# S4 state-space convolution block with layer norms and gated recurrence

A Trainium2 kernel in Tile, and a series of changes to it. Each change is traced through the code, then its result is given.

A set-up phase builds, from the S4 parameters, the powers of the transition matrix (`aps`, `at16`), the input vectors `bm16` and a 128-tap kernel `kh`, which it stores behind a stretch of zeros in the DRAM tile `kpad`. The convolution phase walks 16 groups of 32 channels: `load_taps` reads shifted windows of `kpad` into `t0`, TensorE adds the in-chunk product and the carried state `x` in PSUM with fp16 high and low halves, and ScalarE applies Gelu on the way to `y_d`. The last phase loads `y_d` through `yload`, normalises, adds the residual, transposes, and runs a gated scan over the eight batch entries before `head` writes the output. Pools with a fixed number of slots per tag hold the tiles, and the framework derives every wait from the recorded reads and writes.

## The inputs

The reference program's inputs, by name, type and shape:

~~~text
L0_attn_r: float32 [8, 2048, 512]
L0_attn_B_re: float32 [64]
L0_attn_B_im: float32 [64]
L0_attn_C_re: float32 [512, 64]
L0_attn_C_im: float32 [512, 64]
L0_attn_P_re: float32 [64]
L0_attn_P_im: float32 [64]
L0_attn_Q_re: float32 [64]
L0_attn_Q_im: float32 [64]
L0_attn_diag_re: float32 [64]
L0_attn_diag_im: float32 [64]
L0_attn_step: float32 [1]
L0_attn_D: float32 [1]
L0_ffn_wf: float32 [512, 512]
L0_ffn_uf: float32 [512, 512]
L0_ffn_bf: float32 [512]
L0_ffn_wi: float32 [512, 512]
L0_ffn_ui: float32 [512, 512]
L0_ffn_bi: float32 [512]
L0_ffn_wc: float32 [512, 512]
L0_ffn_uc: float32 [512, 512]
L0_ffn_bc: float32 [512]
L0_ffn_wo: float32 [512, 512]
L0_ffn_uo: float32 [512, 512]
L0_ffn_bo: float32 [512]
L0_ffn_in_c: float32 [512]
~~~

## The kernel

This version passes the check below.

~~~python
import math
from contextlib import ExitStack
import numpy as np
import concourse.bass as bass
import concourse.tile as tile
from concourse import mybir
from concourse._compat import with_exitstack
F16 = mybir.dt.float16
F32 = mybir.dt.float32
I32 = mybir.dt.int32
AF = mybir.ActivationFunctionType
ALU = mybir.AluOpType
AX = mybir.AxisListType
PSUM = bass.MemoryType.PSUM
DRAM = bass.MemoryType.DRAM
P = 128
L = 2048
H = 512
NB = 8
NS = 64
NJ = L // P
G = 32
NG = H // G
GB = G * NB
HS = 16
EPS = 1e-5
SC = 32.0
SW = 64.0
LEV = 7
TCKW = dict(schedule_with_timeline_sim=True)
KT = H // P
ND = (2, 2, 3, 3, 3, 3) + (5, 5) * 5
QRE, QIM, B1, B2, P1, P2, LRE, LIM, STEP, DD = range(10)
@with_exitstack
def s4_gated_block(ctx, tc, a, dbg=None):
    nc = tc.nc
    V, S, T, Q = nc.vector, nc.scalar, nc.tensor, nc.gpsimd
    dma = nc.sync.dma_start
    const = ctx.enter_context(tc.tile_pool(name="const", bufs=1))
    dram = ctx.enter_context(tc.tile_pool(name="dram", bufs=1, space=DRAM))
    kpad = dram.tile([2, H // HS, 2 * P, HS], F16, name="kpad")
    y_d = dram.tile([NJ, P, H // HS, NB, HS], F32, name="y_d")
    x1_d = dram.tile([NJ, P, NB, H], F32, name="x1_d")
    cst = const.tile([P, 2 * P + 3 * NJ + 2], F32, name="cst")
    dma(out=cst, in_=a["consts"])
    ident = cst[:, 0:P]
    jmat = cst[:, P : 2 * P]
    ccos = cst[:, 2 * P : 2 * P + NJ]
    csin = cst[:, 2 * P + NJ : 2 * P + 2 * NJ]
    cnco = cst[:, 2 * P + 2 * NJ : 2 * P + 3 * NJ]
    sg = cst[:, 2 * P + 3 * NJ : 2 * P + 3 * NJ + 1]
    nsg = cst[:, 2 * P + 3 * NJ + 1 : 2 * P + 3 * NJ + 2]
    kctx = ExitStack()
    kp = kctx.enter_context(tc.tile_pool(name="kp", bufs=1))
    pcol = kp.tile([P, 10], F32, name="pcol")
    dma(out=pcol, in_=a["pcol"])
    def col(i):
        return pcol[:, i : i + 1]
    at16 = kp.tile([P, 2, P], F16, name="at16")
    bm16 = kp.tile([P, 2, P], F16, name="bm16")
    aps = kp.tile([P, LEV + 1, 2, P], F16, name="aps")
    ch16 = kp.tile([P, 2, H], F16, name="ch16")
    unsc = const.tile([P, 1], F32, name="unsc")
    def split(hi, lo, src):
        S.activation(hi, src, AF.Copy)
        V.tensor_tensor(lo, src, hi, ALU.subtract)
    nhalf = const.tile([P, NB], F32, name="nhalf")
    V.memset(nhalf, -0.5)
    mu1 = kp.tile([P, NJ, NB], F32, name="mu1")
    rs1 = kp.tile([P, NJ, NB], F32, name="rs1")
    cb = kctx.enter_context(tc.tile_pool(name="cb", bufs=2))
    ectx, mctx, rctx, pctx = ExitStack(), ExitStack(), ExitStack(), ExitStack()
    ce = ectx.enter_context(tc.tile_pool(name="ce", bufs=1))
    cm = mctx.enter_context(tc.tile_pool(name="cm", bufs=1))
    cr = rctx.enter_context(tc.tile_pool(name="cr", bufs=2))
    xp = pctx.enter_context(tc.tile_pool(name="xs", bufs=2, side="right"))
    pm_ = kctx.enter_context(tc.tile_pool(name="pm", bufs=2, space=PSUM))
    with ExitStack() as sctx:
        sp = sctx.enter_context(tc.tile_pool(name="setup", bufs=1, side="right"))
        ps = sctx.enter_context(tc.tile_pool(name="setup_ps", bufs=2, space=PSUM))
        lamb = sp.tile([P, 2 * NS], F32, name="lamb")
        dma(out=lamb, in_=a["lamb"])
        prow = sp.tile([2, 3, 2, NS], F32, name="prow")
        dma(out=prow, in_=a["prow"])
        sg2 = sp.tile([2, 2], F32, name="sg2")
        dma(out=sg2, in_=a["sg2"])
        NQ = NJ
        dri = cb.tile([P, 2, NQ, NS], F32, name="dri", tag="m", bufs=4)
        ck = cb.tile([P, 3, H], F32, name="ck", tag="t0", bufs=3)
        craw, cs, kk = ck[:, 0], ck[:, 1], ck[:, 2]
        khz = cb.tile([P, 3, H], F16, name="khz", tag="t0", bufs=3)
        kh, zz = khz[:, 0:2], khz[:, 2]
        nc.scalar.dma_start(out=craw, in_=a["ct"])
        stc = sp.tile([P, 1], F32, name="stc")
        V.tensor_scalar(stc, col(STEP), 1e-6, None, ALU.max)
        hs = sp.tile([P, 1], F32, name="hs")
        V.tensor_scalar(hs, stc, 0.5, None, ALU.mult)
        rhs_ = sp.tile([P, 1], F32, name="rhs_")
        V.reciprocal(rhs_, hs)
        lre = lamb[:, None, 0:NS].to_broadcast([P, NQ, NS])
        lim = lamb[:, None, NS:].to_broadcast([P, NQ, NS])
        nco = cnco[:, :, None].to_broadcast([P, NQ, NS])
        sth = sp.tile([P, NQ], F32, name="sth")
        V.tensor_scalar(sth, csin, rhs_, None, ALU.mult)
        dre, dim = dri[:, 0], dri[:, 1]
        V.tensor_tensor(dim, nco, lim, ALU.mult)
        Q.tensor_tensor(dre, nco, lre, ALU.mult)
        V.tensor_tensor(dim, dim, sth[:, :, None].to_broadcast([P, NQ, NS]), ALU.add)
        dss = cb.tile([P, 2, NQ, NS], F32, name="dss", tag="m", bufs=4)
        dsq, dsr = dss[:, 0], dss[:, 1]
        S.activation(dsq, dim, AF.Square)
        S.activation(dsr, dre, AF.Square)
        V.tensor_tensor(dsq, dsq, dsr, ALU.add)
        V.reciprocal(dsq, dsq)
        dcat = cb.tile([P, NQ, 2, NS], F32, name="dcat", tag="m", bufs=4)
        Q.tensor_tensor(dcat[:, :, 0, :], dre, dsq, ALU.mult)
        V.tensor_tensor(dcat[:, :, 1, :], dim, dsq, ALU.mult)
        wc = sp.tile([P, 4], F32, name="wc")
        tw = sp.tile([P, 1], F32, name="tw")
        sb2 = sp.tile([P, 1], F32, name="sb2")
        for i, (x1, x2) in enumerate(((B1, B2), (P1, P2))):
            V.tensor_scalar(sb2, col(x2), col(QIM), sg, ALU.mult, ALU.mult)
            V.scalar_tensor_tensor(wc[:, 2 * i : 2 * i + 1], col(x1), col(QRE), sb2, ALU.mult, ALU.add)
            V.tensor_scalar(tw, col(x2), col(QRE), nsg, ALU.mult, ALU.mult)
            V.scalar_tensor_tensor(wc[:, 2 * i + 1 : 2 * i + 2], col(x1), col(QIM), tw, ALU.mult, ALU.add)
        dT = cb.tile([P, NQ, P], F32, name="dT", tag="m", bufs=4)
        for q in range(0, NQ, 4):
            ptr = ps.tile([P, 4, P], F32, name="ptr")
            for i in range(4):
                T.transpose(ptr[:, i, :], dcat[:, q + i].rearrange("p c n -> p (c n)"), ident)
            (S.copy if q % 8 else V.tensor_copy)(dT[:, q : q + 4, :], ptr)
        pk = ps.tile([P, NQ, 4], F32, name="pk", tag="ptr")
        for q in range(NQ):
            T.matmul(pk[:, q, :], lhsT=dT[:, q, :], rhs=wc, start=True, stop=True)
        pq = sp.tile([2, 2, 2, NS], F32, name="pq")
        V.tensor_scalar(pq[:, 0, 0, :], prow[:, 0, 0, :], sg2[:, 0:1], None, ALU.mult)
        V.tensor_scalar(pq[:, 1, 1, :], prow[:, 1, 1, :], sg2[:, 0:1], None, ALU.mult)
        V.tensor_copy(pq[:, 0, 1, :], prow[:, 0, 1, :])
        V.tensor_copy(pq[:, 1, 0, :], prow[:, 1, 0, :])
        one_m = sp.tile([2, 2, NS], F32, name="one_m")
        hneg = sp.tile([P, 1], F32, name="hneg")
        V.tensor_scalar(hneg, hs, -1.0, None, ALU.mult)
        V.tensor_scalar(one_m[:, 0, :], prow[:, 2, 0, :], hneg[0:2], 1.0, ALU.mult, ALU.add)
        V.tensor_scalar(one_m[:, 1, :], prow[:, 2, 1, :], hneg[0:2], None, ALU.mult)
        def cinv(out, z, n, tag):
            w = z.shape[-1]
            sq = sp.tile([n, 2, w], F32, name="sq" + tag)
            V.tensor_tensor(sq, z, z, ALU.mult)
            den = sp.tile([n, w], F32, name="den" + tag)
            V.tensor_tensor(den, sq[:, 0, :], sq[:, 1, :], ALU.add)
            V.reciprocal(den, den)
            V.tensor_tensor(out[:, 0, :], z[:, 0, :], den, ALU.mult)
            V.scalar_tensor_tensor(out[:, 1, :], z[:, 1, :], -1.0, den, ALU.mult, ALU.mult)
        def cmul(out, x, y, n, tag):
            w = x.shape[-1]
            t1 = sp.tile([n, 2, w], F32, name="t1" + tag, tag=f"t1_{n}_{w}")
            t2 = sp.tile([n, 2, w], F32, name="t2" + tag, tag=f"t2_{n}_{w}")
            V.tensor_tensor(t1, x, y, ALU.mult)
            V.tensor_tensor(out[:, 0, :], t1[:, 0, :], t1[:, 1, :], ALU.subtract)
            V.tensor_tensor(t2[:, 0, :], x[:, 0, :], y[:, 1, :], ALU.mult)
            V.tensor_tensor(t2[:, 1, :], x[:, 1, :], y[:, 0, :], ALU.mult)
            V.tensor_tensor(out[:, 1, :], t2[:, 0, :], t2[:, 1, :], ALU.add)
        dgr = sp.tile([2, 2, NS], F32, name="dgr")
        cinv(dgr, one_m, 2, "a")
        dgp = sp.tile([2, 2, NS], F32, name="dgp")
        cmul(dgp, dgr, pq[:, 0], 2, "b")
        bv = sp.tile([2, 2, NS], F32, name="bv")
        cmul(bv, dgr, pq[:, 1], 2, "c")
        qdp = sp.tile([2, 2, NS], F32, name="qdp")
        cmul(qdp, dgp, pq[:, 1], 2, "d")
        ssum = sp.tile([2, 2, 1], F32, name="ssum")
        V.tensor_reduce(ssum, qdp, AX.X, ALU.add)
        s1 = sp.tile([2, 2, 1], F32, name="s1")
        V.tensor_scalar(s1[:, 0, :], ssum[:, 0, :], hs[0:2], 1.0, ALU.mult, ALU.add)
        V.tensor_scalar(s1[:, 1, :], ssum[:, 1, :], hs[0:2], None, ALU.mult)
        s1i = sp.tile([2, 2, 1], F32, name="s1i")
        cinv(s1i, s1, 2, "e")
        V.tensor_scalar(s1i, s1i, stc[0:2], -1.0, ALU.mult, ALU.mult)
        av = sp.tile([2, 2, NS], F32, name="av")
        tav = sp.tile([2, 2, NS], F32, name="tav")
        V.tensor_scalar(tav[:, 0, :], dgp[:, 1, :], s1i[:, 1, :], None, ALU.mult)
        V.tensor_scalar(tav[:, 1, :], dgp[:, 0, :], s1i[:, 1, :], None, ALU.mult)
        V.scalar_tensor_tensor(av[:, 0, :], dgp[:, 0, :], s1i[:, 0, :], tav[:, 0, :], ALU.mult, ALU.subtract)
        V.scalar_tensor_tensor(av[:, 1, :], dgp[:, 1, :], s1i[:, 0, :], tav[:, 1, :], ALU.mult, ALU.add)
        V.tensor_scalar(bv[:, 1, :], bv[:, 1, :], -1.0, None, ALU.mult)
        omc = sp.tile([P, 2, 1], F32, name="omc")
        V.tensor_scalar(omc[:, 0, :], col(LRE), hneg, 1.0, ALU.mult, ALU.add)
        V.tensor_scalar(omc[:, 1, :], col(LIM), hneg, None, ALU.mult)
        dgc = sp.tile([P, 2, 1], F32, name="dgc")
        cinv(dgc, omc, P, "f")
        lc = sp.tile([P, 2, 1], F32, name="lc")
        V.tensor_scalar(lc[:, 0, :], col(LRE), stc, None, ALU.mult)
        V.tensor_scalar(lc[:, 1, :], col(LIM), stc, None, ALU.mult)
        dge = sp.tile([P, 2, 1], F32, name="dge")
        cmul(dge, dgc, lc, P, "g")
        ndge = sp.tile([P, 1], F32, name="ndge")
        V.tensor_scalar(ndge, dge[:, 1, :], -1.0, None, ALU.mult)
        def et(name):
            return sp.tile([P, P], F32, name=name, bufs=2)
        sq16 = cb.tile([P, 16, P], F32, name="sq16", tag="t0", bufs=3)
        e, etr, atr = et("e"), et("etr"), sq16[:, 0]
        atrs = [atr]
        pe = ps.tile([P, P], F32, name="pe")
        T.matmul(pe, lhsT=av.rearrange("p c n -> p (c n)"), rhs=bv.rearrange("p c n -> p (c n)"), start=True, stop=True)
        pt = ps.tile([P, P], F32, name="pt")
        T.matmul(pt, lhsT=bv.rearrange("p c n -> p (c n)"), rhs=av.rearrange("p c n -> p (c n)"), start=True, stop=True)
        V.scalar_tensor_tensor(e, ident, dge[:, 0, :], pe, ALU.mult, ALU.add)
        V.scalar_tensor_tensor(e, jmat, dge[:, 1, :], e, ALU.mult, ALU.add)
        V.scalar_tensor_tensor(etr, ident, dge[:, 0, :], pt, ALU.mult, ALU.add)
        V.scalar_tensor_tensor(etr, jmat, ndge, etr, ALU.mult, ALU.add)
        V.tensor_tensor(atr, etr, ident, ALU.add)
        def keep_a(lv, e):
            af = et("af")
            Q.tensor_tensor(af, e, ident, ALU.add)
            split(aps[:, lv, 0, :], aps[:, lv, 1, :], af)
        keep_a(0, e)
        for lv in range(1, LEV + 1):
            pe = ps.tile([P, P], F32, name="pe")
            T.matmul(pe, lhsT=atr, rhs=e, start=True, stop=True)
            pt = ps.tile([P, P], F32, name="pt")
            T.matmul(pt, lhsT=e, rhs=atr, start=True, stop=True)
            e2, etr2, atr2 = et("e"), et("etr"), sq16[:, lv]
            V.tensor_tensor(e2, pe, e, ALU.add)
            V.tensor_tensor(etr2, pt, etr, ALU.add)
            V.tensor_tensor(atr2, etr2, ident, ALU.add)
            e, etr, atr = e2, etr2, atr2
            atrs.append(atr)
            keep_a(lv, e)
        split(at16[:, 0, :], at16[:, 1, :], atr)
        kc = sp.tile([P, NQ, 4], F32, name="kc")
        V.tensor_tensor(kc, pk, ccos[:, :, None].to_broadcast([P, NQ, 4]), ALU.mult)
        kd = sp.tile([P, 2, NQ], F32, name="kd")
        V.tensor_scalar(kd[:, 0, :], kc[:, :, 2], 1.0, None, ALU.add)
        V.tensor_copy(kd[:, 1, :], kc[:, :, 3])
        kn = sp.tile([P, 2, NQ], F32, name="kn")
        V.tensor_copy(kn, kc[:, :, 0:2].rearrange("p q c -> p c q"))
        ki = sp.tile([P, 2, NQ], F32, name="ki")
        cinv(ki, kd, P, "h")
        kap = sp.tile([P, 2, NQ], F32, name="kap")
        cmul(kap, kn, ki, P, "i")
        e2i = sp.tile([P, 2, NQ], F32, name="e2i")
        V.tensor_copy(e2i, cst[:, 2 * P : 2 * P + 2 * NJ].rearrange("p (c q) -> p c q", c=2))
        ek = sp.tile([P, 2, NQ], F32, name="ek")
        cmul(ek, kap, e2i, P, "j")
        r8 = sp.tile([P, NQ, 8], F32, name="r8")
        V.tensor_copy(r8[:, :, 0:2].rearrange("p q c -> p c q"), e2i)
        V.tensor_copy(r8[:, :, 2:4].rearrange("p q c -> p c q"), ek)
        V.tensor_copy(r8[:, :, 4], csin)
        V.tensor_copy(r8[:, :, 5], cnco)
        V.tensor_copy(r8[:, :, 6], ek[:, 1, :])
        V.tensor_scalar(r8[:, :, 7], ek[:, 0, :], -1.0, None, ALU.mult)
        psum_s = ps.tile([8, 2 * NS], F32, name="psum_s", tag="ptr")
        for q in range(NQ):
            T.matmul(psum_s, lhsT=r8[:, q, :], rhs=dcat[:, q].rearrange("p c n -> p (c n)"), start=(q == 0), stop=(q == NQ - 1))
        s8 = sp.tile([8, 2, 2, NS], F32, name="s8")
        V.tensor_copy(s8, psum_s.rearrange("p (c n) -> p c n", c=2)[:, :, None, :].to_broadcast([8, 2, 2, NS]))
        psw = ps.tile([P, P], F32, name="pt")
        for c in range(2):
            T.matmul(psw[:, 0:4], lhsT=s8[:, c].rearrange("p d n -> p (d n)"), rhs=ident[0:8, 4 * c : 4 * c + 4], start=(c == 0), stop=(c == 1))
        cf = sp.tile([P, 4], F32, name="cf")
        V.tensor_scalar(cf[:, 0:1], col(B1), 1.0 / L, None, ALU.mult)
        V.tensor_scalar(cf[:, 1:2], col(B2), sg, 1.0 / L, ALU.mult, ALU.mult)
        V.tensor_scalar(cf[:, 2:3], col(P1), -1.0 / L, None, ALU.mult)
        V.tensor_scalar(cf[:, 3:4], col(P2), nsg, 1.0 / L, ALU.mult, ALU.mult)
        wprod = sp.tile([P, 4], F32, name="wprod")
        V.tensor_tensor(wprod, psw[:, 0:4], cf, ALU.mult)
        vv = sq16[:, LEV + 1]
        V.tensor_reduce(vv[:, 0:1], wprod, AX.X, ALU.add)
        for lv in range(LEV):
            n = 1 << lv
            pv = ps.tile([P, P], F32, name="pe")
            T.matmul(pv[:, 0:n], lhsT=atrs[lv], rhs=vv[:, 0:n], start=True, stop=True)
            V.tensor_copy(vv[:, n : 2 * n], pv[:, 0:n])
        mx = sp.tile([P, 2], F32, name="mx")
        V.tensor_reduce(mx[:, 0:1], vv, AX.X, ALU.max, apply_absolute_value=True)
        V.tensor_scalar(mx[:, 1:2], col(DD), -1.0, None, ALU.mult)
        V.tensor_tensor(mx[:, 1:2], mx[:, 1:2], col(DD), ALU.max)
        V.tensor_scalar(mx[:, 1:2], mx[:, 1:2], SC / 16384.0, None, ALU.mult)
        mxx = sp.tile([P, 1], F32, name="mxx")
        V.tensor_tensor(mxx, mx[:, 0:1], mx[:, 1:2], ALU.max)
        V.tensor_scalar(mxx, mxx, 1e-30, None, ALU.max)
        pm = ps.tile([P, P], F32, name="pt")
        T.transpose(pm[0:1, :], mxx, ident)
        mrow = sp.tile([1, P], F32, name="mrow")
        V.tensor_reduce(mrow[:, 0:1], pm[0:1, :], AX.X, ALU.max)
        orow = sp.tile([1, P], F32, name="orow")
        V.memset(orow, 1.0)
        pm2 = ps.tile([P, P], F32, name="pe")
        T.matmul(pm2[:, 0:1], lhsT=orow, rhs=mrow[:, 0:1], start=True, stop=True)
        mall = sp.tile([P, 1], F32, name="mall")
        V.tensor_copy(mall, pm2[:, 0:1])
        V.tensor_scalar(mall.bitcast(I32), mall.bitcast(I32), 0x7F800000, None, ALU.bitwise_and)
        svi = sp.tile([P, 1], I32, name="svi")
        V.tensor_scalar(svi, mall.bitcast(I32), -1.0, float(253 << 23), ALU.mult, ALU.add)
        sv = svi.bitcast(F32)
        V.tensor_scalar(unsc, mall, 2.0 / SC, None, ALU.mult)
        vs = sq16[:, LEV + 2]
        V.tensor_scalar(vs, vv, sv, None, ALU.mult)
        pb = ps.tile([P, P], F32, name="pt")
        T.transpose(pb, vs, ident)
        split(bm16[:, 0, :], bm16[:, 1, :], pb)
        V.tensor_scalar(cs, craw, nsg, SC, ALU.mult, ALU.mult)
        split(ch16[:, 0, :], ch16[:, 1, :], cs)
        pkk = ps.tile([P, H], F32, name="ptr")
        T.matmul(pkk, lhsT=vs, rhs=cs, start=True, stop=True)
        V.tensor_copy(kk, pkk)
        dsc = sp.tile([P, 1], F32, name="dsc")
        V.tensor_scalar(dsc, col(DD), sv, SC, ALU.mult, ALU.mult)
        V.tensor_scalar(kk[0:1, :], kk[0:1, :], dsc[0:1], None, ALU.add)
        split(kh[:, 0, :], kh[:, 1, :], kk)
        V.memset(zz, 0.0)
        for hl in range(2):
            dma(out=kpad[hl, :, 0 : P - 1].rearrange("g t h -> t g h"), in_=zz[0 : P - 1].rearrange("p (g h) -> p g h", h=HS))
            dma(out=kpad[hl, :, P - 1 : 2 * P - 1].rearrange("g t h -> t g h"), in_=kh[:, hl, :].rearrange("p (g h) -> p g h", h=HS))
    WORDER = (0, 1, 2, 4, 5, 6, 3, 7)
    wts, wls, wpool = {}, {}, {}
    def open_weights(n, bufs):
        wpool[n] = ctx.enter_context(tc.tile_pool(name=f"fw{n}", bufs=bufs, side="right", reuse_waits="tile"))
    def weight_load(w, k, n):
        wls[w, k] = wpool[n].tile([P, 2, H], F32, name="wl")
        d = dma(out=wls[w, k], in_=a["wt"][w, k : k + 2].rearrange("k p m -> p k m"))
        if w in WORDER[6:]:
            tc.keep_in_program_order(d)
    def weight_split(w, k, n):
        if w not in wts:
            i = WORDER.index(w)
            wts[w] = wpool[0 if i < 2 else 1 if i < 6 else 3].tile([P, 2, KT, H], F16, name=f"w{w}", bufs=1)
        hi, lo, wl = wts[w][:, 0, k : k + 2], wts[w][:, 1, k : k + 2], wls.pop((w, k))
        S.activation(hi, wl, AF.Copy, scale=SW)
        V.scalar_tensor_tensor(lo, wl, SW, hi, ALU.mult, ALU.subtract)
    def mm3(out, w, x, start=True, stop=True):
        T.matmul(out, lhsT=w(0), rhs=x(0), start=start, stop=False)
        T.matmul(out, lhsT=w(1), rhs=x(0), start=False, stop=False)
        T.matmul(out, lhsT=w(0), rhs=x(1), start=False, stop=stop)
    yrow = {}
    def yload(q, cj, tp, sl=slice(0, H // HS)):
        if (q, cj, tp) not in yrow:
            yrow[q, cj, tp] = FE.tile([P, H // HS, 2, HS], F32, name=f"y{cj}", bufs=1)
        dma(out=yrow[q, cj, tp][:, sl], in_=y_d[2 * q + cj, :, sl, 2 * tp : 2 * tp + 2])
    JQ = 8
    JP = 2
    MAN = {mybir.EngineType.PE, mybir.EngineType.Activation, mybir.EngineType.DVE, mybir.EngineType.Pool}
    with ExitStack() as cctx:
        px = cctx.enter_context(tc.tile_pool(name="px", bufs=3, space=PSUM, reuse_waits="tile"))
        py = cctx.enter_context(tc.tile_pool(name="py", bufs=3, space=PSUM, reuse_waits="tile"))
        us, xs_, ms, t0s, xgs, pxs, pys, ys = ({} for _ in range(8))
        def stats(j):
            HB, nd = NB // 2, ND[j]
            mv = xp.tile([P, NB, 2], F32, name="mv")
            sm = xp.tile([P, 3, NB], F32, name="sm")
            ve = xp.tile([P, NB], F32, name="ve")
            st = xp.tile([P, NB, 6], F32, name="st")
            xh = []
            for i in range(2):
                tag = ("y", "xg", "y", "xg", "u2")[(2 * j + i) % 5]
                xh.append((cr if tag == "xg" else ce if tag == "u2" else cb).tile([P, NG, HB, G], F32, name="xs", tag=tag, bufs=1 if tag == "u2" else 2))
                dma(out=xh[i], in_=a["xr"][j, :, :, i * HB : (i + 1) * HB])
            row = lambda b: xh[b // HB][:, :, b % HB, :]
            for b in range(nd):
                V.bn_stats(st[:, b, :], row(b))
                V.bn_aggr(mv[:, b, :], st[:, b, :])
            na = NB - nd
            for b in range(na):
                jk = xp.tile([P, NG, G], F16, name="jk", bufs=1)
                S.activation(jk, row(nd + b), AF.Copy, accum_out=sm[:, 0, b : b + 1])
            S.mul(sm[:, 1, 0:na], sm[:, 0, 0:na], -1.0 / H)
            for b in range(na):
                jk = xp.tile([P, NG, G], F16, name="jk", bufs=1)
                S.activation(jk, row(nd + b), AF.Square, bias=sm[:, 1, b : b + 1], accum_out=sm[:, 2, b : b + 1])
            Q.tensor_scalar(ve[:, 0:nd], mv[:, 0:nd, 1], EPS, None, ALU.add)
            Q.tensor_scalar(ve[:, nd:], sm[:, 2, 0:na], 1.0 / H, EPS, ALU.mult, ALU.add)
            Q.tensor_tensor(rs1[:, j, :], ve, nhalf, ALU.pow)
            Q.tensor_copy(mu1[:, j, 0:nd], mv[:, 0:nd, 0])
            Q.tensor_scalar(mu1[:, j, nd:], sm[:, 1, 0:na], -1.0, None, ALU.mult)
            xc = xp.tile([P, 2, NB, G], F32, name="xc")
            for i in range(2):
                bs = slice(i * HB, (i + 1) * HB)
                Q.tensor_tensor(xc[:, :, bs], xh[i][:, 0:2], mu1[:, None, j, bs, None].to_broadcast([P, 2, HB, G]), ALU.subtract)
            V.tensor_tensor(xc, xc, rs1[:, None, j, :, None].to_broadcast([P, 2, NB, G]), ALU.mult)
            for g in range(2):
                xv = xc[:, g].rearrange("p b h -> p h b")
                S.activation(us[g][:, j, 0], xv, AF.Copy)
                Q.tensor_tensor(us[g][:, j, 1], xv, us[g][:, j, 0], ALU.subtract)
        def load_x(g):
            us[g] = (cb, cr, ce)[g % 3].tile([P, NJ, 2, G, NB], F16, name="u", tag=f"u{g % 3}", bufs=1)
            for jq in range(NJ // JQ):
                xg = cr.tile([P, JQ, NB, G], F32, name="xg")
                dma(out=xg, in_=a["xr"][jq * JQ : (jq + 1) * JQ, :, g].rearrange("j p b h -> p j b h"))
                xgs[g, jq] = xg
        def norm_x(g, jp, part):
            if g not in us or not 0 <= jp < NJ // JP:
                return
            j0 = jp * JP
            js = slice(j0, j0 + JP)
            u, xg = us[g], xgs[g, j0 // JQ][:, j0 % JQ : j0 % JQ + JP]
            x3, xv = xg.rearrange("p j b h -> p (j b) h"), xg.rearrange("p j b h -> p j h b")
            bc = lambda m: m[:, js, :].rearrange("p j b -> p (j b)")[:, :, None].to_broadcast([P, JP * NB, G])
            if part == 0:
                Q.tensor_tensor(x3, x3, bc(mu1), ALU.subtract)
            elif part == 1:
                V.tensor_tensor(x3, x3, bc(rs1), ALU.mult)
            elif part == 2:
                S.activation(u[:, js, 0], xv, AF.Copy)
            else:
                Q.tensor_tensor(u[:, js, 1], xv, u[:, js, 0], ALU.subtract)
        def chain_in(g, j):
            if j == 0:
                xs_[g] = (ce, cb)[g % 2].tile([P, NJ - 1, 2, GB], F16, name="x", bufs=1)
            u = us[g].rearrange("p j i h b -> p j i (h b)")
            pxs[g, j] = px.tile([P, GB], F32, name="pxt")
            mm3(pxs[g, j], lambda i: bm16[:, i, :], lambda i: u[:, j, i, :], stop=(j == 0))
        def chain_step(g, j):
            x, pxt = xs_[g], pxs.pop((g, j))
            if j:
                mm3(pxt, lambda i: at16[:, i, :], lambda i: x[:, j - 1, i, :], start=False)
            split(x[:, j, 0, :], x[:, j, 1, :], pxt)
        def load_taps(g):
            for sl in (2 * g, 2 * g + 1):
                t0 = cb.tile([P, 2, P, HS], F16, name="t0", bufs=3)
                base = kpad[:, sl, 0:P, :]
                tap = bass.AP(base.tensor, base.offset, [[HS, P], [2 * P * H, 2], [1, P * HS]])
                dma(out=t0.rearrange("p i t h -> p i (t h)"), in_=tap)
                t0s[sl] = t0
                m = cb.tile([P, 2, P, HS], F16, name="m", bufs=4)
                Q.tensor_copy(m[:, :, 0:4, :], mb[:, :, :, sl * HS : (sl + 1) * HS])
                ms[sl] = m
        def tap_step(sl, lv, k):
            m, n = ms[sl], 1 << lv
            kw = min(n, 512 // HS)
            pmt = pm_.tile([P, 512], F32, name="pmt")
            pv = pmt[:, 0 : kw * HS]
            mm3(pv, lambda i: aps[:, lv, i, :], lambda i: m[:, i, k : k + kw, :].rearrange("p k h -> p (k h)"))
            split(m[:, 0, n + k : n + k + kw, :].rearrange("p k h -> p (k h)"),
                  m[:, 1, n + k : n + k + kw, :].rearrange("p k h -> p (k h)"), pv)
        def tap_steps(g):
            steps = [(lv, k) for lv in range(2, LEV) for k in range(0, 1 << lv, min(1 << lv, 512 // HS))]
            return [(sl, lv, k) for lv, k in steps for sl in (2 * g, 2 * g + 1)]
        def conv_mm(g, c):
            u, x = us[g], xs_[g]
            if c % 2 == 0:
                pys[g] = py.tile([P, 4, NJ * NB], F32, name="pyt")
            for hg in (2 * c, 2 * c + 1):
                sl, hm = 2 * g + hg // HS, hg % HS
                t0, m = t0s[sl], ms[sl]
                o = pys[g][:, hg % 4, :]
                mm3(o, lambda i: t0[:, i, :, hm], lambda i: u[:, :, i, hg, :], stop=False)
                mm3(o[:, NB:], lambda i: m[:, i, :, hm], lambda i: x[:, :, i, hg * NB : (hg + 1) * NB], start=False)
        def conv_out(g, c4):
            h4 = c4 * 4 % HS
            if h4 == 0:
                ys[g] = cb.tile([P, NJ * NB, HS], F32, name="y")
            y = ys[g]
            S.activation(y[:, :, h4 : h4 + 4].rearrange("p c h -> p h c"), pys[g], AF.Gelu, scale=unsc)
            if h4 == HS - 4:
                sl = (g * G + c4 * 4) // HS
                dma(out=y_d[:, :, sl].rearrange("j p b h -> p j (b h)"), in_=y.rearrange("p (j b) h -> p j (b h)", b=NB))
        def conv_last(g):
            u, x, JH = us[g], xs_[g], NJ // 2
            yt = {}
            for j0 in (0, JH):
                for sl in (2 * g, 2 * g + 1):
                    t0, m = t0s[sl], ms[sl]
                    if j0 == 0:
                        yt[sl] = cb.tile([P, 2, JH * NB, HS], F32, name="y")
                    y = yt[sl][:, j0 // JH]
                    for h8 in range(0, HS, 8):
                        pyt = py.tile([P, 8, JH * NB], F32, name="pyt")
                        for hm in range(h8, h8 + 8):
                            hg = sl % 2 * HS + hm
                            o, c = pyt[:, hm - h8], NB if j0 == 0 else 0
                            mm3(o, lambda i: t0[:, i, :, hm], lambda i: u[:, j0 : j0 + JH, i, hg, :], stop=False)
                            mm3(o[:, c:], lambda i: m[:, i, :, hm],
                                lambda i: x[:, max(j0 - 1, 0) : j0 + JH - 1, i, hg * NB : (hg + 1) * NB], start=False)
                        S.activation(y[:, :, h8 : h8 + 8].rearrange("p c h -> p h c"), pyt, AF.Gelu, scale=unsc)
                    d = dma(out=y_d[j0 : j0 + JH, :, sl].rearrange("j p b h -> p j (b h)"), in_=y.rearrange("p (j b) h -> p j (b h)", b=NB))
                if j0 == 0:
                    with tc.issue_after(d.ins):
                        for cj in range(2):
                            yload(0, cj, 0, slice(2 * g, 2 * g + 2))
        mb = cm.tile([P, 2, 4, H], F16, name="mb")
        for k in range(4):
            pmt = pm_.tile([P, 512], F32, name="pmt")
            lv, src = ((0, None), (0, 0), (1, 0), (1, 1))[k]
            mm3(pmt, lambda i: aps[:, lv, i, :], lambda i: ch16[:, i, :] if src is None else mb[:, i, src, :])
            split(mb[:, 0, k, :], mb[:, 1, k, :], pmt)
        for g in range(2):
            us[g] = (cb, cr, ce)[g % 3].tile([P, NJ, 2, G, NB], F16, name="u", tag=f"u{g % 3}", bufs=1)
        for j in range(NJ):
            stats(j)
            for g in range(2):
                if j < NJ - 1:
                    chain_in(g, j)
                    chain_step(g, j)
        for g in range(2):
            load_taps(g)
            for st_ in tap_steps(g):
                tap_step(*st_)
        pctx.close()
        wa = [(w, k, 0) for w in WORDER[:2] for k in (0, 2)]
        wb = [(w, k, i % 2) for i, (w, k) in enumerate((w, k) for w in WORDER[2:6] for k in (0, 2))]
        wjobs = {
            1: {4 * i: (wa[i - 1 : i] if i else [], wa[i : i + 1]) for i in range(4)},
            2: {1: (wa[3:], [])},
            NG - 2: {i + i // 2: ([], wb[i : i + 1]) for i in range(8)},
        }
        for i in range(8):
            wjobs[NG - 2].setdefault(i + i // 2 + 3, ([], []))[0].append(wb[i])
        for g in range(NG):
            nxt, nn = g + 1 < NG, g < NG - 2
            ahead = g > 0 and nxt
            if g == 1:
                open_weights(0, 1)
            if g == NG - 2:
                rctx.close()
                open_weights(1, 1)
            if not nxt:
                ectx.close()
                FR = ctx.enter_context(tc.tile_pool(name="fr", bufs=1, side="right", reuse_waits="tile"))
                fcol = FR.tile([P, 4, KT], F32, name="fcol")
                dma(out=fcol, in_=a["fcol"])
                bo = FR.tile([P, H], F32, name="bo")
                dma(out=bo, in_=a["bo"])
                for cj in range(2):
                    yload(0, cj, 0, slice(2 * g - 2, 2 * g))
            with tc.manual_schedule(engines=MAN):
                if ahead:
                    load_taps(g + 1)
                    if g == NG - 2:
                        mctx.close()
                        FE = ctx.enter_context(tc.tile_pool(name="fe", bufs=1, side="right", reuse_waits="tile"))
                        for cj in range(2):
                            yload(0, cj, 0, slice(0, 2 * g))
                    taps = tap_steps(g + 1)
                    chain_in(g + 1, 0)
                if nn:
                    load_x(g + 2)
                if not nxt:
                    conv_last(g)
                    continue
                for s_ in range(NJ):
                    if ahead and s_ < NJ - 1:
                        chain_step(g + 1, s_)
                    if s_ % 2 == 0 and s_:
                        conv_out(g, s_ // 2 - 1)
                    conv_mm(g, s_)
                    if ahead and 1 <= s_ <= 12:
                        tap_step(*taps[s_ - 1])
                    if ahead and s_ < NJ - 2:
                        chain_in(g + 1, s_ + 1)
                    k = s_ // 2
                    if nn:
                        for part, lag in ((0, 0), (2, 1)) if s_ % 2 == 0 else ((1, 0), (3, 1)):
                            norm_x(g + 2, k - lag, part)
                        if s_ == NJ - 1:
                            norm_x(g + 2, k, 2)
                            norm_x(g + 2, k, 3)
                    if g in wjobs:
                        for (w, kk_, n) in wjobs[g].get(s_, ((), ()))[0]:
                            weight_split(w, kk_, n)
                        for (w, kk_, n) in wjobs[g].get(s_, ((), ()))[1]:
                            weight_load(w, kk_, n)
                conv_out(g, NJ // 2 - 1)
    kctx.close()
    FT = ctx.enter_context(tc.tile_pool(name="ft", bufs=2, reuse_waits="tile"))
    FW2 = wpool[3] = ctx.enter_context(tc.tile_pool(name="fw3", bufs=1, reuse_waits="tile"))
    pz = ctx.enter_context(tc.tile_pool(name="pz", bufs=1, space=PSUM, reuse_waits="tile"))
    pg = ctx.enter_context(tc.tile_pool(name="pg", bufs=3, space=PSUM, reuse_waits="tile"))
    def lnstat(src, tag):
        n = len(src)
        st = FT.tile([P, n, 6], F32, name="st" + tag)
        mv = FT.tile([P, n, 2], F32, name="mv" + tag, bufs=4)
        for i, v in enumerate(src):
            V.bn_stats(st[:, i], v)
        for i in range(n):
            V.bn_aggr(mv[:, i], st[:, i])
        rs = FT.tile([P, n], F32, name="rs" + tag, bufs=4)
        V.tensor_scalar(rs, mv[:, :, 1], EPS, None, ALU.add)
        Q.tensor_tensor(rs, rs, nhalf[:, 0:n], ALU.pow)
        return [(mv[:, i, 0:1], rs[:, i : i + 1]) for i in range(n)]
    x1s, xts, xns, c16, cst_ = {}, {}, {}, {}, {}
    NQB = NJ // 2
    BP = 2 * P
    def prep(q, t, cjs=(0, 1)):
        for cj in cjs:
            if t % 2 == 0 and (q or t):
                yload(q, cj, t // 2)
        xv, yv = {}, {}
        for cj in cjs:
            r = FR.tile([P, H], F32, name=f"xr{cj}")
            dma(out=r, in_=a["r"][t, (2 * q + cj) * P : (2 * q + cj + 1) * P])
            xv[cj] = r.rearrange("p (g h) -> p g h", h=HS)
            yv[cj] = yrow[q, cj, t // 2][:, :, t % 2]
        for cj, (mu, rs) in zip(cjs, lnstat(yv.values(), "y")):
            x1 = x1s[q, t, cj] = FT.tile([P, H], F32, name="x1", bufs=4)
            x1v = x1.rearrange("p (g h) -> p g h", h=HS)
            V.tensor_scalar(x1v, yv[cj], mu, rs, ALU.subtract, ALU.mult)
            V.tensor_tensor(x1v, x1v, xv[cj], ALU.add)
            dma(out=x1_d[2 * q + cj, :, t], in_=x1)
    def norm(q, t, cjs=(0, 1)):
        x1 = [x1s.pop((q, t, cj)) for cj in cjs]
        for i, (mu, rs) in enumerate(lnstat(x1, "x")):
            xn = xns[q, t, cjs[i]] = FT.tile([P, H], F32, name="xn", bufs=4)
            V.tensor_scalar(xn, x1[i], mu, rs, ALU.subtract, ALU.mult)
    def turn(q, t, cjs=(0, 1)):
        if (q, t) not in xts:
            xts[q, t] = FT.tile([P, 2, KT, BP], F16, name="xt", bufs=11)
        xt = xts[q, t]
        for cj in cjs:
            xn = xns.pop((q, t, cj))
            pt = pz.tile([P, KT, P], F32, name="pt", tag="pz" if (q, cj) == (0, 1) else "pt")
            for k in range(KT):
                T.transpose(pt[:, k], xn[:, k * P : (k + 1) * P], ident)
            cs = slice(cj * P, (cj + 1) * P)
            split(xt[:, 0, :, cs], xt[:, 1, :, cs], pt)
    def scan(q, t, mr=range(KT)):
        xt = xts[q, t]
        for m in mr:
            ms = slice(m * P, (m + 1) * P)
            pfi = pg.tile([P, 2, BP], F32, name="pfi")
            pgg = pg.tile([P, BP], F32, name="pgg")
            outs = (pfi[:, 0], pfi[:, 1], pgg)
            for gt in range(3):
                for k in range(KT):
                    mm3(outs[gt], lambda i: wts[gt][:, i, k, ms], lambda i: xt[:, i, k], start=(k == 0 and gt != 1), stop=(t == 0 and k == KT - 1 and gt != 0))
            if t:
                for gt in range(3):
                    for k in range(KT):
                        mm3(outs[gt], lambda i: wts[4 + gt][:, i, k, ms], lambda i: c16[q, t - 1, k][:, i], start=False, stop=(k == KT - 1 and gt != 0))
            bs = bias if t else bias0
            gate = []
            for gt in range(3):
                r = FT.tile([P, BP], F32, name=f"gate{gt}")
                S.activation(r, outs[gt], AF.Tanh, scale=gsc[gt], bias=bs[:, gt, m : m + 1])
                gate.append(r)
            cd = cst_[q, t, m] = FT.tile([P, BP], F32, name=f"cd{m}")
            ch = c16[q, t, m] = FT.tile([P, 2, BP], F16, name=f"ch{m}")
            a2 = FT.tile([P, BP], F32, name="a2")
            if t:
                V.scalar_tensor_tensor(a2, gate[0], 1.0, cst_[q, t - 1, m], ALU.add, ALU.mult)
            else:
                V.tensor_scalar(a2, gate[0], 1.0, c0d[:, m : m + 1], ALU.add, ALU.mult)
            V.scalar_tensor_tensor(gate[1], gate[1], 1.0, gate[2], ALU.add, ALU.mult)
            V.scalar_tensor_tensor(cd, a2, 0.5, gate[1], ALU.mult, ALU.add)
            S.activation(ch[:, 0], cd, AF.Copy, scale=0.5)
            V.scalar_tensor_tensor(ch[:, 1], cd, 0.5, ch[:, 0], ALU.mult, ALU.subtract)
    uo = {}
    def zbank(q):
        if q < NQB - 1:
            return pz.tile([P, H], F32, name="pz")
        return pg.tile([P, 2, BP], F32, name="pfi").rearrange("p a b -> p (a b)")
    def last(q):
        for cj in range(2):
            cs = slice(cj * P, (cj + 1) * P)
            z = zbank(q)
            for k in range(KT):
                mm3(z, lambda i: c16[q, NB - 1, k][:, i, cs], lambda i: wts[7][:, i, k], start=(k == 0), stop=(k == KT - 1))
            u_ = FT.tile([P, H], F32, name=f"uo{cj}", bufs=1)
            V.tensor_tensor(u_, z, bo, ALU.add)
            uo[q, cj] = u_
    def head(q, t):
        hv = []
        for cj in range(2):
            cs = slice(cj * P, (cj + 1) * P)
            z = zbank(q)
            for k in range(KT):
                mm3(z, lambda i: xts[q, t][:, i, k, cs], lambda i: wts[3][:, i, k], start=(k == 0), stop=(k == KT - 1))
            h = FT.tile([P, H], F32, name="h", bufs=4)
            V.tensor_tensor(h, z, uo[q, cj], ALU.add)
            S.activation(h, h, AF.Tanh, scale=1.0 / SW)
            hv.append(h)
        apart = (q, t) == (NQB - 1, NB - 1)
        for cj, (mu, rs) in enumerate(lnstat(hv[:1], "h1") + lnstat(hv[1:], "h1") if apart else lnstat(hv, "h")):
            x1r = FT.tile([P, H], F32, name="x1r", **(dict(tag="x1", bufs=4) if q == NQB - 1 and cj else dict(bufs=3)))
            dma(out=x1r, in_=x1_d[2 * q + cj, :, t])
            V.tensor_scalar(hv[cj], hv[cj], mu, rs, ALU.subtract, ALU.mult)
            (V if (q, t) >= (NQB - 1, NB - 2) else Q).tensor_tensor(x1r, x1r, hv[cj], ALU.add)
            dma(out=a["out"][2 * q + cj, :, t], in_=x1r)
    V.tensor_scalar(bo, bo, SW, None, ALU.mult)
    gsc = (0.5 / SW, 0.5 / SW, 1.0 / SW)
    bias = FR.tile([P, 3, KT], F32, name="bias")
    V.tensor_scalar(bias[:, 0:2], fcol[:, 0:2], 0.5, None, ALU.mult)
    V.tensor_copy(bias[:, 2], fcol[:, 2])
    c0h = FR.tile([P, 2, KT], F16, name="c0h")
    V.tensor_copy(c0h[:, 0], fcol[:, 3])
    V.tensor_tensor(c0h[:, 1], fcol[:, 3], c0h[:, 0], ALU.subtract)
    c0d = FR.tile([P, KT], F32, name="c0d")
    V.tensor_scalar(c0d, fcol[:, 3], 2.0, None, ALU.mult)
    bias0 = FR.tile([P, 3, KT], F32, name="bias0")
    with tc.manual_schedule(engines=MAN):
        pc0 = pz.tile([P, H], F32, name="pz")
        for gt in range(3):
            for m in range(KT):
                o = pc0[:, gt * KT + m : gt * KT + m + 1]
                for k in range(KT):
                    mm3(o, lambda i: wts[4 + gt][:, i, k, m * P : (m + 1) * P], lambda i: c0h[:, i, k : k + 1],
                        start=(k == 0), stop=(k == KT - 1))
        prep(0, 0)
        norm(0, 0)
        for gt in range(3):
            V.scalar_tensor_tensor(bias0[:, gt], pc0[:, gt * KT : (gt + 1) * KT], gsc[gt], bias[:, gt], ALU.mult, ALU.add)
        turn(0, 0)
        prep(0, 1)
        norm(0, 1)
        scan(0, 0, (0, 1, 2))
        turn(0, 1)
        scan(0, 0, (3,))
        prep(0, 2)
        norm(0, 2)
        scan(0, 1, (0, 1, 2))
        turn(0, 2)
        scan(0, 1, (3,))
        prep(0, 3)
        norm(0, 3)
        turn(0, 3)
    AHEAD = 2
    steps = [(q, t) for q in range(NQB) for t in range(NB)]
    for i, (q, t) in enumerate(steps):
        if 1 < i < len(steps) - AHEAD:
            prep(*steps[i + AHEAD])
            norm(*steps[i + AHEAD])
            turn(*steps[i + AHEAD])
        if i > 1:
            scan(q, t)
        if i == 2:
            for w in WORDER[6:]:
                for k in (0, 2):
                    weight_load(w, k, k // 2)
                    weight_split(w, k, k // 2)
        if q:
            head(q - 1, t)
        if t == NB - 1:
            last(q)
    for t in range(NB):
        head(NQB - 1, t)
_CONSTS = {}
def _constants():
    if not _CONSTS:
        th = np.pi * (np.arange(L).reshape(P, NJ)) / L
        c = np.cos(th)
        c.reshape(-1)[L // 2] = 0.0
        s = np.sin(th)
        eye = np.eye(P)
        jm = np.zeros((P, P))
        jm[:NS, NS:] = -np.eye(NS)
        jm[NS:, :NS] = np.eye(NS)
        sgn = np.concatenate([-np.ones(NS), np.ones(NS)])[:, None]
        _CONSTS["consts"] = np.concatenate([eye, jm, c, s, -c, sgn, -sgn], axis=1).astype(np.float32)
        _CONSTS["sg2"] = np.array([[1.0, 0.0], [-1.0, 0.0]], np.float32)
    return _CONSTS
def _arrays(d):
    g = lambda n: np.asarray(d[n], dtype=np.float32)
    a = dict(_constants())
    dup = lambda v: np.concatenate([v, v])
    pair = lambda u, v: np.concatenate([u, v])
    qr, qi = g("L0_attn_Q_re"), g("L0_attn_Q_im")
    br, bi = g("L0_attn_B_re"), g("L0_attn_B_im")
    pr, pi = g("L0_attn_P_re"), g("L0_attn_P_im")
    lr, li = g("L0_attn_diag_re"), g("L0_attn_diag_im")
    a["pcol"] = np.stack(
        [dup(qr), dup(qi), pair(br, bi), pair(bi, br), pair(pr, pi), pair(pi, pr), dup(lr), dup(li),
         np.broadcast_to(g("L0_attn_step"), (P,)), np.broadcast_to(g("L0_attn_D"), (P,))], axis=1)
    a["lamb"] = np.broadcast_to(pair(lr, li), (P, 2 * NS))
    a["prow"] = np.stack([np.stack([np.stack([pr, pi]), np.stack([qr, qi]), np.stack([lr, li])]),
                          np.stack([np.stack([pi, pr]), np.stack([qi, qr]), np.stack([lr, li])])])
    a["ct"] = np.concatenate([g("L0_attn_C_re").T, g("L0_attn_C_im").T], axis=0)
    r = g("L0_attn_r").reshape(NB, NJ, P, NG, G)
    a["xr"] = r[:, :, ::-1].transpose(1, 2, 3, 0, 4)
    w = np.stack([g("L0_ffn_" + n) for n in ("wf", "wi", "wc", "wo", "uf", "ui", "uc", "uo")])
    a["wt"] = w.transpose(0, 2, 1).reshape(8, KT, P, H)
    a["fcol"] = np.stack([g("L0_ffn_" + n).reshape(KT, P) for n in ("bf", "bi", "bc", "in_c")]).transpose(2, 0, 1)
    a["bo"] = np.broadcast_to(g("L0_ffn_bo"), (P, H))
    a["r"] = g("L0_attn_r")
    return {k: np.ascontiguousarray(v) for k, v in a.items()}
def kernel(**inputs):
    import concourse.bacc as bacc
    from concourse.bass_utils import run_bass_kernel_spmd
    nc = bacc.Bacc("TRN2", target_bir_lowering=False, num_devices=1)
    arrays = {f"in_{k}": v for k, v in _arrays(inputs).items()}
    a = {k[3:]: nc.dram_tensor(k, v.shape, mybir.dt.from_np(v.dtype), kind="ExternalInput").ap() for k, v in arrays.items()}
    a["out"] = nc.dram_tensor("out", (NJ, P, NB, H), F32, kind="ExternalOutput").ap()
    with tile.TileContext(nc, **TCKW) as tc:
        s4_gated_block(tc, a)
    r = run_bass_kernel_spmd(nc, [arrays], core_ids=[0])
    return np.ascontiguousarray(r.results[0]["out"].transpose(2, 0, 1, 3)).reshape(NB, L, H)
~~~

## The check

Each version is built for the chip and then run in the instruction-level simulator with its race detector on. The run must end, and the outputs must be finite and agree with the reference within bounds. A version can fail by a data race (a PSUM bank conflict among them), a semaphore race, a deadlock, NaN or inf, wrong values, a read of memory that it has not written, or a refusal by the build. The simulator fills memory that was never written with NaN and refuses most reads of bytes that still belong to an earlier tile. Tile gives a tile its slot at its first write; tiles of one tag take their slots in the order in which the code first writes them, while other ready work may be reordered; a deadlock over slots is found when the kernel is built.

## Change 1, to the kernel above

~~~diff
--- before.py
+++ after.py
@@ -29,7 +29,10 @@
 LEV = 7
 TCKW = dict(schedule_with_timeline_sim=True)
 KT = H // P
-ND = (2, 2, 3, 3, 3, 3) + (5, 5) * 5
+WS = (1, 4, 6, 8, 10, 11, 13, 14)
+JF = 2
+ND1 = 3
+ND = (2, 2, 3, 3, 3, 3) + (5,) * 10
 QRE, QIM, B1, B2, P1, P2, LRE, LIM, STEP, DD = range(10)
 @with_exitstack
 def s4_gated_block(ctx, tc, a, dbg=None):
@@ -89,8 +92,11 @@
         ck = cb.tile([P, 3, H], F32, name="ck", tag="t0", bufs=3)
         craw, cs, kk = ck[:, 0], ck[:, 1], ck[:, 2]
         khz = cb.tile([P, 3, H], F16, name="khz", tag="t0", bufs=3)
-        kh, zz = khz[:, 0:2], khz[:, 2]
+        kh, zz = khz[:, 0:2], khz[0 : H // HS, 2]
         nc.scalar.dma_start(out=craw, in_=a["ct"])
+        V.memset(zz, 0.0)
+        for hl in range(2):
+            nc.scalar.dma_start(out=kpad[hl, :, 0:P].rearrange("g (i t) h -> g i (t h)", i=4), in_=zz[:, None, :].to_broadcast([H // HS, 4, H]))
         stc = sp.tile([P, 1], F32, name="stc")
         V.tensor_scalar(stc, col(STEP), 1e-6, None, ALU.max)
         hs = sp.tile([P, 1], F32, name="hs")
@@ -308,10 +314,8 @@
         V.tensor_scalar(dsc, col(DD), sv, SC, ALU.mult, ALU.mult)
         V.tensor_scalar(kk[0:1, :], kk[0:1, :], dsc[0:1], None, ALU.add)
         split(kh[:, 0, :], kh[:, 1, :], kk)
-        V.memset(zz, 0.0)
         for hl in range(2):
-            dma(out=kpad[hl, :, 0 : P - 1].rearrange("g t h -> t g h"), in_=zz[0 : P - 1].rearrange("p (g h) -> p g h", h=HS))
-            dma(out=kpad[hl, :, P - 1 : 2 * P - 1].rearrange("g t h -> t g h"), in_=kh[:, hl, :].rearrange("p (g h) -> p g h", h=HS))
+            dma(out=kpad[hl, :, P : 2 * P].rearrange("g t h -> t g h"), in_=kh[:, hl, :].rearrange("p (g h) -> p g h", h=HS))
     WORDER = (0, 1, 2, 4, 5, 6, 3, 7)
     wts, wls, wpool = {}, {}, {}
     def open_weights(n, bufs):
@@ -417,7 +421,7 @@
         def load_taps(g):
             for sl in (2 * g, 2 * g + 1):
                 t0 = cb.tile([P, 2, P, HS], F16, name="t0", bufs=3)
-                base = kpad[:, sl, 0:P, :]
+                base = kpad[:, sl, 1 : P + 1, :]
                 tap = bass.AP(base.tensor, base.offset, [[HS, P], [2 * P * H, 2], [1, P * HS]])
                 dma(out=t0.rearrange("p i t h -> p i (t h)"), in_=tap)
                 t0s[sl] = t0
~~~

The change zeroes rows 0 to P-1 of `kpad` early from a 32-partition `zz`, stores `kh` at rows P to 2P-1, starts the `load_taps` window at row 1, and respells `ND` beside three new constants. Two things are to be checked: whether the window still pairs each tap with the same lag inside written rows, and whether `khz`, now first written early, leaves tag `t0` enough slots.

`zz` is now `khz[0 : H // HS, 2]`, 32 partitions of 512 zeros, and `kpad[hl, :, 0:P]` seen as `g i (t h)` is 32 by 4 by 512, so each partition fills rows 0 to 127 of one slice with four copies. The Trainium skill's page "DMA: Bandwidth & Descriptors" allows a source to repeat. `kh` fills rows 128 to 255, tap n at row 128 + n. Partition p, column t of the window reads row 1 + p + t, between 1 and 255, which is lag p + t - 127. The version it starts from read row p + t with tap n at row 127 + n, again lag p + t - 127. Every row read has a writer.

Tag `t0` has 3 slots, and set-up uses three tiles of it: `ck`, `khz` and `sq16`, first written in that order. Each finds a free slot. The first `load_taps` tile is the fourth, and its slot comes from set-up readers that need no further `t0` tile. The later `split` into `khz[:, 0:2]` leaves `zz` alone. `ND` keeps its 16 values.

Verdict: it passes the check.

Result: the version passed the check.

## Change 2, on top of change 1

~~~diff
--- before.py
+++ after.py
@@ -29,10 +29,7 @@
 LEV = 7
 TCKW = dict(schedule_with_timeline_sim=True)
 KT = H // P
-WS = (1, 4, 6, 8, 10, 11, 13, 14)
-JF = 2
-ND1 = 3
-ND = (2, 2, 3, 3, 3, 3) + (5,) * 10
+ND = (2, 2, 3, 3, 3, 3) + (5, 5) * 5
 QRE, QIM, B1, B2, P1, P2, LRE, LIM, STEP, DD = range(10)
 @with_exitstack
 def s4_gated_block(ctx, tc, a, dbg=None):
@@ -270,13 +267,91 @@
         V.tensor_scalar(cf[:, 3:4], col(P2), nsg, 1.0 / L, ALU.mult, ALU.mult)
         wprod = sp.tile([P, 4], F32, name="wprod")
         V.tensor_tensor(wprod, psw[:, 0:4], cf, ALU.mult)
+        sq16 = cb.tile([P, 16, P], F32, name="sq16", tag="t0", bufs=3)
         vv = sq16[:, LEV + 1]
         V.tensor_reduce(vv[:, 0:1], wprod, AX.X, ALU.add)
-        for lv in range(LEV):
+        pq = sp.tile([2, 2, 2, NS], F32, name="pq")
+        V.tensor_scalar(pq[:, 0, 0, :], prow[:, 0, 0, :], sg2[:, 0:1], None, ALU.mult)
+        V.tensor_scalar(pq[:, 1, 1, :], prow[:, 1, 1, :], sg2[:, 0:1], None, ALU.mult)
+        V.tensor_copy(pq[:, 0, 1, :], prow[:, 0, 1, :])
+        V.tensor_copy(pq[:, 1, 0, :], prow[:, 1, 0, :])
+        one_m = sp.tile([2, 2, NS], F32, name="one_m")
+        hneg = sp.tile([P, 1], F32, name="hneg")
+        V.tensor_scalar(hneg, hs, -1.0, None, ALU.mult)
+        V.tensor_scalar(one_m[:, 0, :], prow[:, 2, 0, :], hneg[0:2], 1.0, ALU.mult, ALU.add)
+        V.tensor_scalar(one_m[:, 1, :], prow[:, 2, 1, :], hneg[0:2], None, ALU.mult)
+        dgr = sp.tile([2, 2, NS], F32, name="dgr")
+        cinv(dgr, one_m, 2, "a")
+        dgp = sp.tile([2, 2, NS], F32, name="dgp")
+        cmul(dgp, dgr, pq[:, 0], 2, "b")
+        bv = sp.tile([2, 2, NS], F32, name="bv")
+        cmul(bv, dgr, pq[:, 1], 2, "c")
+        qdp = sp.tile([2, 2, NS], F32, name="qdp")
+        cmul(qdp, dgp, pq[:, 1], 2, "d")
+        ssum = sp.tile([2, 2, 1], F32, name="ssum")
+        V.tensor_reduce(ssum, qdp, AX.X, ALU.add)
+        s1 = sp.tile([2, 2, 1], F32, name="s1")
+        V.tensor_scalar(s1[:, 0, :], ssum[:, 0, :], hs[0:2], 1.0, ALU.mult, ALU.add)
+        V.tensor_scalar(s1[:, 1, :], ssum[:, 1, :], hs[0:2], None, ALU.mult)
+        s1i = sp.tile([2, 2, 1], F32, name="s1i")
+        cinv(s1i, s1, 2, "e")
+        V.tensor_scalar(s1i, s1i, stc[0:2], -1.0, ALU.mult, ALU.mult)
+        av = sp.tile([2, 2, NS], F32, name="av")
+        tav = sp.tile([2, 2, NS], F32, name="tav")
+        V.tensor_scalar(tav[:, 0, :], dgp[:, 1, :], s1i[:, 1, :], None, ALU.mult)
+        V.tensor_scalar(tav[:, 1, :], dgp[:, 0, :], s1i[:, 1, :], None, ALU.mult)
+        V.scalar_tensor_tensor(av[:, 0, :], dgp[:, 0, :], s1i[:, 0, :], tav[:, 0, :], ALU.mult, ALU.subtract)
+        V.scalar_tensor_tensor(av[:, 1, :], dgp[:, 1, :], s1i[:, 0, :], tav[:, 1, :], ALU.mult, ALU.add)
+        V.tensor_scalar(bv[:, 1, :], bv[:, 1, :], -1.0, None, ALU.mult)
+        omc = sp.tile([P, 2, 1], F32, name="omc")
+        V.tensor_scalar(omc[:, 0, :], col(LRE), hneg, 1.0, ALU.mult, ALU.add)
+        V.tensor_scalar(omc[:, 1, :], col(LIM), hneg, None, ALU.mult)
+        dgc = sp.tile([P, 2, 1], F32, name="dgc")
+        cinv(dgc, omc, P, "f")
+        lc = sp.tile([P, 2, 1], F32, name="lc")
+        V.tensor_scalar(lc[:, 0, :], col(LRE), stc, None, ALU.mult)
+        V.tensor_scalar(lc[:, 1, :], col(LIM), stc, None, ALU.mult)
+        dge = sp.tile([P, 2, 1], F32, name="dge")
+        cmul(dge, dgc, lc, P, "g")
+        ndge = sp.tile([P, 1], F32, name="ndge")
+        V.tensor_scalar(ndge, dge[:, 1, :], -1.0, None, ALU.mult)
+        def et(name):
+            return sp.tile([P, P], F32, name=name, bufs=2)
+        e, etr, atr = et("e"), et("etr"), sq16[:, 0]
+        atrs = [atr]
+        pe = ps.tile([P, P], F32, name="pe")
+        T.matmul(pe, lhsT=av.rearrange("p c n -> p (c n)"), rhs=bv.rearrange("p c n -> p (c n)"), start=True, stop=True)
+        pt = ps.tile([P, P], F32, name="pt")
+        T.matmul(pt, lhsT=bv.rearrange("p c n -> p (c n)"), rhs=av.rearrange("p c n -> p (c n)"), start=True, stop=True)
+        V.scalar_tensor_tensor(e, ident, dge[:, 0, :], pe, ALU.mult, ALU.add)
+        V.scalar_tensor_tensor(e, jmat, dge[:, 1, :], e, ALU.mult, ALU.add)
+        V.scalar_tensor_tensor(etr, ident, dge[:, 0, :], pt, ALU.mult, ALU.add)
+        V.scalar_tensor_tensor(etr, jmat, ndge, etr, ALU.mult, ALU.add)
+        V.tensor_tensor(atr, etr, ident, ALU.add)
+        def keep_a(lv, e):
+            af = et("af")
+            Q.tensor_tensor(af, e, ident, ALU.add)
+            split(aps[:, lv, 0, :], aps[:, lv, 1, :], af)
+        def double_v(lv, atr):
             n = 1 << lv
             pv = ps.tile([P, P], F32, name="pe")
-            T.matmul(pv[:, 0:n], lhsT=atrs[lv], rhs=vv[:, 0:n], start=True, stop=True)
+            T.matmul(pv[:, 0:n], lhsT=atr, rhs=vv[:, 0:n], start=True, stop=True)
             V.tensor_copy(vv[:, n : 2 * n], pv[:, 0:n])
+        keep_a(0, e)
+        for lv in range(1, LEV + 1):
+            pe = ps.tile([P, P], F32, name="pe")
+            T.matmul(pe, lhsT=atr, rhs=e, start=True, stop=True)
+            pt = ps.tile([P, P], F32, name="pt")
+            T.matmul(pt, lhsT=e, rhs=atr, start=True, stop=True)
+            e2, etr2, atr2 = et("e"), et("etr"), sq16[:, lv]
+            V.tensor_tensor(e2, pe, e, ALU.add)
+            V.tensor_tensor(etr2, pt, etr, ALU.add)
+            V.tensor_tensor(atr2, etr2, ident, ALU.add)
+            e, etr, atr = e2, etr2, atr2
+            double_v(lv - 1, atrs[-1])
+            atrs.append(atr)
+            keep_a(lv, e)
+        split(at16[:, 0, :], at16[:, 1, :], atr)
         mx = sp.tile([P, 2], F32, name="mx")
         V.tensor_reduce(mx[:, 0:1], vv, AX.X, ALU.max, apply_absolute_value=True)
         V.tensor_scalar(mx[:, 1:2], col(DD), -1.0, None, ALU.mult)
~~~

The change adds, after `wprod`, a second copy of the set-up from `pq` to `at16` with a new `sq16`, and doubles `vv` inside its squaring loop through `double_v`. Two things are to be checked: whether the new `sq16` can get a `t0` slot while `ck` and `khz` are live, and whether `double_v(lv - 1, atrs[-1])` uses the power and the filled columns that the old loop used.

Tag `t0` has 3 slots and its set-up tiles are first written in the order `ck`, `khz`, old `sq16`, new `sq16`. `ck` stays live until the `split` of `kk` and `khz` until the `kpad` stores, both below the new block, so the new `sq16` needs the old one's slot. The old one's accessors are its eight `atr` writes, the squaring matmuls, and the first `split(at16[:, 0, :], at16[:, 1, :], atr)`. All stand above `kc` and read nothing from the new block, so the release comes and the reduce into `vv[:, 0:1]` proceeds. `atr`, `atrs`, `vv` and `vs` then name the new tile only. The repeated `sp` tags pass from old copy to new in the same one direction, and `aps` and `at16` are rewritten with equal values.

In pass `lv`, `atrs.append(atr)` follows `double_v(lv - 1, atrs[-1])`, so `atrs[-1]` is `sq16[:, lv - 1]`. With n = 1 << (lv - 1), columns 0 to n - 1 produce n to 2n - 1. Passes 1 to 7 fill columns 1 to 127, with the pairing of the old loop's levels 0 to 6. Powers use indices 0 to 7, `vv` 8 and `vs` 9, without overlap.

Verdict: it passes the check.

Result: the version passed the check.

## Change 3, on top of change 1

This one passes the check and is taken as given; a later change starts from it.

~~~diff
--- before.py
+++ after.py
@@ -29,10 +29,7 @@
 LEV = 7
 TCKW = dict(schedule_with_timeline_sim=True)
 KT = H // P
-WS = (1, 4, 6, 8, 10, 11, 13, 14)
-JF = 2
-ND1 = 3
-ND = (2, 2, 3, 3, 3, 3) + (5,) * 10
+ND = (2, 2, 3, 3, 3, 3) + (5, 5) * 5
 QRE, QIM, B1, B2, P1, P2, LRE, LIM, STEP, DD = range(10)
 @with_exitstack
 def s4_gated_block(ctx, tc, a, dbg=None):
~~~

## Change 4, on top of change 3

~~~diff
--- before.py
+++ after.py
@@ -529,8 +529,6 @@
                     if g == NG - 2:
                         mctx.close()
                         FE = ctx.enter_context(tc.tile_pool(name="fe", bufs=1, side="right", reuse_waits="tile"))
-                        for cj in range(2):
-                            yload(0, cj, 0, slice(0, 2 * g))
                     taps = tap_steps(g + 1)
                     chain_in(g + 1, 0)
                 if nn:
~~~

The change removes the two `yload` calls that, at `g == NG - 2`, load slices 0 to `2 * g - 1` of `y_d` into the first `FE` tiles. Two things are to be checked: whether the remaining `yload` calls fill every slice of `yrow[0, cj, 0]` that `prep(0, 0)` reads, and whether the `FE` tiles, now first written later, still get their slots safely.

`yrow[0, cj, 0]` has `H // HS` = 32 slices. At `g` = 15 the call with `slice(2 * g - 2, 2 * g)` loads slices 28 and 29, and `conv_last` loads 30 and 31 with `slice(2 * g, 2 * g + 2)`. `prep` guards its own `yload` by `t % 2 == 0 and (q or t)`, which is false at (0, 0) and at (0, 1). Slices 0 to 27 have no writer left. Yet `yv[cj] = yrow[q, cj, t // 2][:, :, t % 2]` spans all 32, so the first `V.bn_stats(st[:, i], v)`, on `y0`, reads 512 elements per partition, of which 448 were never loaded.

`y0` is the first tile of its tag in `FE`, so its slot is free when the load of slices 28 and 29 first writes it. But `FE` opens right after `mctx.close()` gives back `cm`, whose only tile is `mb`, and the other open pools leave under 9 KiB of the usable 208 KiB that the Trainium skill's page "SBUF — State Buffer" gives, 8 KiB of it from `mb`, so `y0` is placed on bytes that `mb` filled. Where no load has replaced them, those bytes still belong to `mb`, and the simulator refuses the read. A chip would be harmed too: stale fp16 pairs taken as fp32 would enter the mean, the variance and `x1`.

Verdict: it reads memory that it has not written, or goes out of bounds.

Result: the version read memory that it had not written, or went out of bounds.

~~~text
RuntimeError: Attempt to read data for sbuf tensor y0_8507 (id: 523) accessed memory that's potentially conflicting with
  - mb_523 (line 481, id: 112)
~~~

## Change 5, on top of change 2

~~~diff
--- before.py
+++ after.py
@@ -89,11 +89,8 @@
         ck = cb.tile([P, 3, H], F32, name="ck", tag="t0", bufs=3)
         craw, cs, kk = ck[:, 0], ck[:, 1], ck[:, 2]
         khz = cb.tile([P, 3, H], F16, name="khz", tag="t0", bufs=3)
-        kh, zz = khz[:, 0:2], khz[0 : H // HS, 2]
+        kh, zz = khz[:, 0:2], khz[:, 2]
         nc.scalar.dma_start(out=craw, in_=a["ct"])
-        V.memset(zz, 0.0)
-        for hl in range(2):
-            nc.scalar.dma_start(out=kpad[hl, :, 0:P].rearrange("g (i t) h -> g i (t h)", i=4), in_=zz[:, None, :].to_broadcast([H // HS, 4, H]))
         stc = sp.tile([P, 1], F32, name="stc")
         V.tensor_scalar(stc, col(STEP), 1e-6, None, ALU.max)
         hs = sp.tile([P, 1], F32, name="hs")
@@ -496,7 +493,7 @@
         def load_taps(g):
             for sl in (2 * g, 2 * g + 1):
                 t0 = cb.tile([P, 2, P, HS], F16, name="t0", bufs=3)
-                base = kpad[:, sl, 1 : P + 1, :]
+                base = kpad[:, sl, 0:P, :]
                 tap = bass.AP(base.tensor, base.offset, [[HS, P], [2 * P * H, 2], [1, P * HS]])
                 dma(out=t0.rearrange("p i t h -> p i (t h)"), in_=tap)
                 t0s[sl] = t0
~~~

The change removes the early memset of `zz` and its DMAs into rows 0 to P-1 of `kpad`, gives `zz` all partitions, and starts the `load_taps` window at row 0. Two things are to be checked: whether every `kpad` row inside that window is written before it is read, and whether the window's start agrees with the row at which `kh` is stored, so that each tap has its lag.

Only one statement still writes `kpad`: `dma(out=kpad[hl, :, P : 2 * P].rearrange("g t h -> t g h"), ...)`, run for both `hl`, which fills rows 128 to 255 of every slice. Rows 0 to 127 have no writer, and `zz` is now neither written nor read. The window starts at `kpad[:, sl, 0:P, :]`, so partition p, column t reads row p + t, between 0 and 254. The row lies below 128 whenever p + t is at most 127, which is 128 × 129 / 2 = 8,256 of the 16,384 pairs, in both halves and all 16 channels. The first `load_taps` DMA, for slice 0, therefore takes over half of its source from memory that the simulator filled with NaN.

The start also disagrees with the store. Row 128 + n holds tap n, so row p + t now gives lag p + t - 128 where p + t - 127 is needed, and row 255 is never read. That second fault would show only in the sums of `conv_mm` and `conv_last`, after the DMA has met the NaN. A chip would be harmed as well, since the causal zeros are whatever DRAM held.

Verdict: it produces NaN or inf.

Result: the version produced NaN or inf.

~~~text
NonfiniteError: kpad_60 has 264192 nan elements, 50.390625%
~~~
